# A change to a kernel

A Trainium2 kernel in raw Bass. Each change is traced through the code before it is run; then its result is given, and at the end why.

## The inputs

From the reference program:

~~~python
kernel_name = 'mk_recurrent_d1_jaxref_r4_ee35cf'
_drawn_inputs = setup_inputs
def setup_inputs(seed: int=0):
    np.random.seed(seed)
    _w = jnp.asarray
    def _L0_attn_setup():
        import jax, jax.numpy as jnp
        import numpy as np
        N_HEADS = 16
        ROPE_BASE = 10000.0
        def _rope(x):
            B, L, H, Dh = x.shape
            half = Dh // 2
            inv_freq = 1.0 / ROPE_BASE ** (jnp.arange(0, half, dtype=jnp.float32) / half)
            ang = jnp.arange(L, dtype=jnp.float32)[:, None] * inv_freq[None, :]
            cos = jnp.concatenate([jnp.cos(ang), jnp.cos(ang)], axis=-1).astype(x.dtype)
            sin = jnp.concatenate([jnp.sin(ang), jnp.sin(ang)], axis=-1).astype(x.dtype)
            cos = cos[None, :, None, :]
            sin = sin[None, :, None, :]
            x1, x2 = (x[..., :half], x[..., half:])
            rot = jnp.concatenate([-x2, x1], axis=-1)
            return x * cos + rot * sin
        key = jax.random.key(seed)
        k1, k2, k3 = jax.random.split(key, 3)
        B, L, D = (2, 512, 256)
        x = jax.random.normal(k1, (B, L, D), dtype=jnp.float32)
        w_qkv = jax.random.normal(k2, (3 * D, D), dtype=jnp.float32) * D ** (-0.5)
        w_out = jax.random.normal(k3, (D, D), dtype=jnp.float32) * D ** (-0.5)
        return {'x': x, 'w_qkv': w_qkv, 'w_out': w_out}
    _L0_attn_in = _L0_attn_setup()
    def _L0_ffn_setup():
        import jax, jax.numpy as jnp
        import numpy as np
        B, S, H, E, D = (4, 1024, 256, 8, 64)
        key = jax.random.key(seed)
        k0, k1, k2, k3, k4 = jax.random.split(key, 5)
        scale_h = 1.0 / np.sqrt(H)
        scale_d = 1.0 / np.sqrt(D)
        return {'x': jax.random.normal(k0, (B, S, H), dtype=jnp.float32), 'gate_w': jax.random.normal(k1, (E, H), dtype=jnp.float32) * scale_h, 'wg': jax.random.normal(k2, (E, H, D), dtype=jnp.float32) * scale_h, 'wu': jax.random.normal(k3, (E, H, D), dtype=jnp.float32) * scale_h, 'wd': jax.random.normal(k4, (E, D, H), dtype=jnp.float32) * scale_d}
    _L0_ffn_in = _L0_ffn_setup()
    _d = {'L0_attn_x': _L0_attn_in['x'], 'L0_attn_w_qkv': _L0_attn_in['w_qkv'], 'L0_attn_w_out': _L0_attn_in['w_out'], 'L0_ffn_gate_w': _L0_ffn_in['gate_w'], 'L0_ffn_wg': _L0_ffn_in['wg'], 'L0_ffn_wu': _L0_ffn_in['wu'], 'L0_ffn_wd': _L0_ffn_in['wd']}
    _x0 = _d['L0_attn_x']
    _d['L0_attn_x'] = jax.random.normal(jax.random.fold_in(jax.random.key(seed), 1), (2, 2048, 256), dtype=_x0.dtype)
    del _x0
    return _d
def setup_inputs(seed=0):
    import zlib
    import numpy as np
    out = dict(_drawn_inputs(seed))
    spreads = {}
    factors = {}
    for name, (base, spread) in spreads.items():
        noise = np.random.default_rng([zlib.crc32(name.encode()), seed]).standard_normal(out[name].shape)
        drawn = base * np.exp(spread * noise) if base else spread * noise
        out[name] = jnp.asarray(drawn.astype(out[name].dtype))
    for name, factor in factors.items():
        out[name] = (out[name] * factor).astype(out[name].dtype)
    return out
~~~

## The kernel

This version passes the check below. Parts that the changes do not touch are left out, as marked.

~~~python
import concourse.bass as bass
from concourse import mybir
from contextlib import ExitStack
def layer_kernel(nc, x_in, w_in, wout_in, wg_in, wu_in, wd_in, rope_in, ident_in, rank_in, out):
    F32, BF16, F32R = mybir.dt.float32, mybir.dt.bfloat16, mybir.dt.float32r
    ALU, ACT, AX = mybir.AluOpType, mybir.ActivationFunctionType, mybir.AxisListType
    B, L, D = 2, 2048, 256
    H, DH = 16, 16
    E, DE = 8, 64
    P = 128
    NT = B * L // P
    GT = 4
    NG = NT // GT
    W = GT * P
    KC = D // P
    KB = L // P
    XCUT = (0, GT, 2 * GT, 4 * GT, NT)
    LAG = 2
    EARLY = KB + 4
    NF = NT + E - 1
    ZR = 3
    FG = 3
    XR = 3
    SC = 14
    FB = 2
    QK = 2 * D
    VG = D + E
    NPART = 2
    KR = 3 * DH
    KS = KR + NPART
    ABASE = 64
    HM = 2 * KC
    NM = NPART * HM
    NH = B * H
    QT = L // W
    SCALE = DH ** -0.5
    EPS = 1e-5
    NC = B * KC
    NR = 4
    CP = NH // 2 // NC
    LOADS = 4
    CUTS = 4
    NBB = 3
    PVB = 3
    AB = 4
    AHEAD = KB + 5
    x_v = x_in.rearrange("b (t p) d -> p (b t) d", p=P)
    out_v = out.rearrange("b (t p) d -> p (b t) d", p=P)
    ctx = ExitStack()
    with ctx:
        def sb(name, shape, dt=F32):
            return ctx.enter_context(nc.sbuf_tensor(name, shape, dt))
        def sem(name):
            return ctx.enter_context(nc.semaphore(name))
        parts_d = nc.dram_tensor("parts_d", (NPART, 2, B * D, L), F32, kind="Internal").ap()
        onum_d = nc.dram_tensor("onum_d", (B * D, L), F32, kind="Internal").ap()
        orec_d = nc.dram_tensor("orec_d", (NH, L), F32, kind="Internal").ap()
        xs_d = nc.dram_tensor("xs_d", (NF * P, D), F32, kind="Internal").ap()
        ys_d = nc.dram_tensor("ys_d", (NF * P, D), F32, kind="Internal").ap()
        x_sb = sb("x_sb", [P, NT, D])
        v_sb = sb("v_sb", [P, NT, D])
        gate = sb("gate", [P, NT, D])
        rope = sb("rope", [P, NT, 3 * DH // 2])
        ident = sb("ident", [P, P])
        before_b = sb("before_b", [P, P], BF16)
        ones_b = sb("ones_b", [P, P], BF16)
        rank = sb("rank", [P, E])
        mean = sb("mean", [P, NT])
        rstd = sb("rstd", [P, NT])
        qs = [sb(f"qs{i}", [P, L]) for i in range(2)]
        ks = [sb(f"ks{i}", [P, L]) for i in range(2)]
        ARENA = 18800
        arena = sb("arena", [P, ARENA])
        at = [0]
        def cut(shape, dt=F32):
            n = 1
            for s in shape:
                n *= s
            words = n * (2 if dt == BF16 else 4) // 4
            flat = arena[:, at[0]:at[0] + words]
            at[0] += words
            assert at[0] <= ARENA
            if dt == BF16:
                flat = flat.bitcast(BF16)
            if len(shape) == 1:
                return flat
            names = "abcd"[:len(shape)]
            return flat.rearrange(f"p ({' '.join(names)}) -> p {' '.join(names)}", **dict(zip(names, shape)))
        w_sb = cut([KC, QK + VG])
        xnT = [cut([KC, W]) for _ in range(2)]
        qk_s = [cut([QK]) for _ in range(GT)]
        setup_at = at[0]
        stats = cut([NT, 6])
        tmp = cut([4, NT])
        at[0] = setup_at
        ra = [cut([QK]) for _ in range(2)]
        rb = [cut([QK]) for _ in range(2)]
        rq = [cut([QK]) for _ in range(2)]
        logits = cut([NT, E])
        GROUPS_END = at[0]
        at[0] = 0
        onum = cut([NC, L])
        orec = cut([L])
        HEADS_AT = at[0]
        assert HEADS_AT >= GROUPS_END
        at[0] = 0
# ... lines 107 to 116 left out
        at[0] = HEADS_AT
# ... lines 118 to 126 left out
        after_prob, at[0] = at[0], res_at
        res = [cut([2, D]) for _ in range(NR)]
        assert at[0] <= after_prob
        at[0] = after_prob
# ... lines 131 to 134 left out
        after_zeros, at[0] = at[0], zeros_at
# ... lines 136 to 143 left out
        at[0] = after_zeros
# ... lines 145 to 153 left out
        ps = ctx.enter_context(nc.psum_tensor("ps", [P, 8, 512], F32))
        def bank_b(i):
            return ps[:, i, :].bitcast(BF16)
        x_loaded = [sem(f"x_loaded{i}") for i in range(len(XCUT) - 1)]
        first_loaded = sem("first_loaded")
        weights_loaded = sem("weights_loaded")
        stats_done = sem("stats_done")
        dve_step = sem("dve_step")
        var_ready = sem("var_ready")
        std_ready = sem("std_ready")
        centered = sem("centered")
        xn_ready = sem("xn_ready")
        xt_done = sem("xt_done")
        xt_out = sem("xt_out")
        qkv_done = sem("qkv_done")
        qkv_out = sem("qkv_out")
        rotated = sem("rotated")
# ... lines 171 to 201 left out
        first_ones = sem("first_ones")
# ... lines 203 to 224 left out
        PSTORES = 16 * NPART * 2
        NW = 2
        NP = NH // 2
        BUSES = [[len(range((i - s) % NBB, KB * QT, NBB)) for i in range(NBB)] for s in range(2)]
        PAIR_BUSES = [BUSES[0][i] + BUSES[1][i] for i in range(NBB)]
        NB2 = KB // 2
        ENDT = KB // 2
        SETUP_STEPS = 14
        from_one = [*pv_done, *exp_done, *o_out, *o_stored, *a_reduced, *spread_in, *rec_stored]
        counters_set = sem("counters_set")
        def past(n):
            return n + 1
        def b_bank(s, kb, c):
            return (kb * QT + c + s) % NBB
        def b_before(pi, s, kb, c):
            bank = b_bank(s, kb, c)
            return pi * PAIR_BUSES[bank] + (s * BUSES[0][bank] + (kb * QT + c) // NBB)
        block = ctx.enter_context(nc.Block())
        def stack_loads(eng, head, qstack, kstack, base, done):
            rows = bass.ds(head * DH, DH)
            eng.dma_start(qstack[base:base + 2 * DH, :],
                          parts_d[0, 0, rows, :].unsqueeze(0).to_broadcast([2, DH, L])).then_inc(done, 16)
            eng.dma_start(qstack[base + 2 * DH:base + 3 * DH, :], parts_d[1, 0, rows, :]).then_inc(done, 16)
            eng.dma_start(kstack[base:base + 2 * DH, :], parts_d[:, 1, rows, :]).then_inc(done, 16)
            eng.dma_start(kstack[base + 2 * DH:base + 3 * DH, :], parts_d[0, 1, rows, :]).then_inc(done, 16)
        @block.sync
        def _(sp):
            for i, (lo, hi) in enumerate(zip(XCUT, XCUT[1:])):
                sp.dma_start(x_sb[:, lo:hi, :], x_v[:, lo:hi, :]).then_inc(x_loaded[i], 16)
            sp.wait_ge(counters_set, 1)
            def clear_rows(i):
                sp.wait_ge(pads_zeroed, 1)
                sp.dma_start(xs_d[i * ZR * P:(i + 1) * ZR * P, :].rearrange("(p z) d -> p z d", z=ZR),
                             zeros).then_inc(rows_zeroed, 16)
            for p in range(NT // 2):
                b, t = divmod(p, KB // 2)
                sp.wait_ge(pt_out, 2 * p + 2)
                for m in range(NPART * 2):
                    a, qk = divmod(m, 2)
                    sp.dma_start(parts_d[a, qk, b * D:(b + 1) * D, t * 2 * P:(t + 1) * 2 * P].rearrange(
                        "(c p) t -> p c t", p=P),
                        pst[p % 2][:, m * KC:(m + 1) * KC, :]).then_inc(parts_stored[p % 2], 16)
                if p == NT // 4 - 1:
                    for i in range(2):
                        sp.wait_ge(parts_stored[i], PSTORES * NT // 8)
                    sp.wait_ge(first_ones, 2)
                    stack_loads(sp, 0, qs[0], ks[0], ABASE, a_loaded[0])
                if p == NT // 4:
                    stack_loads(sp, 0, qs[0], ks[0], 0, loaded[0])
                if p == NT // 4 + 1:
                    stack_loads(sp, 1, qs[1], ks[1], ABASE, a_loaded[1])
                if p == NT // 4 + 2:
                    stack_loads(sp, 1, qs[1], ks[1], 0, loaded[1])
                if p < NF // ZR:
                    clear_rows(p)
            def load_a(head, s):
                stack_loads(sp, head, qs[s], ks[s], ABASE, a_loaded[s])
            def load(head, s):
                stack_loads(sp, head, qs[s], ks[s], 0, loaded[s])
            def shift(head, s):
                sp.wait_ge(mrow_ready, head + 1)
                for q in range(4):
                    sp.dma_start(qs[s][KR:KS, :].rearrange("a (t q i) -> a t q i", q=4, i=32)[:, :, q, :],
                                 mrow[32 * q:32 * (q + 1), :]).then_inc(shift_loaded[s], 16)
            def store_sums(head, s, pi):
                sp.wait_ge(o_out[s], past(pi + 1))
                sp.wait_ge(rec_stored[s], past(pi * 16))
                sp.dma_start(spread[s], osb[s][0:P:32, :]).then_inc(spread_in[s], 16)
                for c in range(QT):
                    sp.dma_start(onum_d[bass.ds(head * DH, DH), c * W:(c + 1) * W],
                                 osb[s][32 * c + 1:32 * c + 1 + DH, :]).then_inc(o_stored[s], 16)
            def store_inverse(head, s, pi):
                sp.wait_ge(rec_ready[s], pi + 1 + s)
                sp.dma_start(orec_d[bass.ds(head, 1), :].rearrange("h (c t) -> (h c) t", t=L // P),
                             spread[s]).then_inc(rec_stored[s], 16)
            def load_chunk(m, p0, p1):
                rows = slice(p0 * 2 * DH, p1 * 2 * DH)
                heads = slice((m * CP + p0) * 2, (m * CP + p1) * 2)
                if m:
                    sp.wait_ge(chunk_weighed, m)
                for s in range(2):
                    sp.wait_ge(o_stored[s], past(16 * QT * (m * CP + p1)))
                sp.dma_start(onum[rows, m, :], onum_d[m * P + rows.start:m * P + rows.stop, :]).then_inc(chunk_loaded, 16)
                for s in range(2):
                    sp.wait_ge(rec_stored[s], past(16 * (m * CP + p1)))
                src = orec_d[heads, :].unsqueeze(1).to_broadcast([(p1 - p0) * 2, DH, L])
                sp.dma_start(orec[rows, :], src).then_inc(chunk_loaded, 16)
            shift(0, 0)
            for i in range(2):
# ... lines 314 to 316 left out
            def load_sorted(g):
                if g >= XR:
                    sp.wait_ge(xs_turned, (g - XR + 1) * FG)
                sp.dma_start(xs[g % XR], xs_d[g * FG * P:(g + 1) * FG * P, :].rearrange(
                    "(z p) d -> p z d", p=P)).then_inc(xs_loaded[g % XR], 16)
            def store_sorted(g):
                sp.wait_ge(y_out, (g + 1) * FG)
                sp.dma_start(ys_d[g * FG * P:(g + 1) * FG * P, :].rearrange("(z p) d -> p z d", p=P),
                             ysb[g % XR]).then_inc(y_stored[g % XR], 16)
            def load_experts():
                sp.wait_ge(won_ready, 1)
                for k in range(KC):
                    for i, src in enumerate((wg_in, wu_in)):
                        sp.dma_start(wgu[:, k, :, i * DE:(i + 1) * DE],
                                     src[:, k, :].rearrange("p (e f) -> p e f", f=DE)).then_inc(expert_weights, 16)
                for i in range(2):
                    sp.dma_start(wd2[0:DE, :, :].rearrange("p (c i) d -> p c i d", i=2)[:, :, i, :],
                                 wd_in[i * DE:(i + 1) * DE, :, :]).then_inc(expert_weights, 16)
            def experts():
                sp.wait_ge(rows_sorted, 16 * NT)
                for g in range(XR):
                    load_sorted(g)
                for g in range(NF // FG):
                    if XR <= g + XR - 1 < NF // FG:
                        load_sorted(g + XR - 1)
                    store_sorted(g)
# ... lines 343 to 362 left out
            for m in range(NC):
# ... lines 364 to 366 left out
                if m == 0:
                    for i in range(XR):
                        sp.wait_ge(y_stored[i], 16 * len(range(i, NF // FG, XR)))
                if not peeled:
                    load_chunk(m, 0, CP)
# ... lines 372 to 376 left out
        def _(act):
            for dst, src in ((ident[:], ident_in), (w_sb, w_in)):
                act.dma_start(dst, src).then_inc(first_loaded, 16)
            for dst, src in ((rope[:], rope_in), (rank[:], rank_in)):
                act.dma_start(dst, src).then_inc(weights_loaded, 16)
            act.dma_start(wo_sb, wout_in).then_inc(wo_loaded, 16)
            act.wait_ge(counters_set, 1)
            act.wait_ge(var_ready, 1)
            nc.scalar.activation(tmp[:, 3, 0:GT], tmp[:, 2, 0:GT], ACT.Sqrt).then_inc(std_ready, 1)
            def xt_copy(n, i):
                act.wait_ge(xt_done, n * 2 + (i + 1))
                if n > 1:
                    act.wait_ge(qkv_done, (n - 1) * GT)
                nc.scalar.copy(xnT[n % 2][:, :, i * 2 * P:(i + 1) * 2 * P],
                               ps[:, 4, :].rearrange("p (k t) -> p k t", k=KC)).then_inc(xt_out, 1)
            def qkv_copy(t):
                o = 2 * (t % 2)
                act.wait_ge(qkv_done, t + 1)
                if t >= GT:
                    act.wait_ge(rotated, t - GT + 1)
                nc.scalar.copy(qk_s[t % GT], ps[:, o, :])
                nc.scalar.copy(v_sb[:, t:t + 1, :], ps[:, o + 1, 0:D].unsqueeze(1))
                nc.scalar.copy(logits[:, t, :], ps[:, o + 1, D:VG]).then_inc(qkv_out, 1)
            def high_part(t):
                p, half = divmod(t, 2)
                act.wait_ge(pt_done, t + 1)
                if p >= 2 and half == 0:
                    act.wait_ge(parts_stored[p % 2], p // 2 * PSTORES)
                nc.scalar.copy(pst[p % 2][:, 0:HM, half * P:(half + 1) * P].bitcast(F32R),
                               ps[:, 5, :].rearrange("p (m t) -> p m t", m=HM)).then_inc(hi_out, 1)
            xt_copy(0, 0)
            xt_copy(0, 1)
            act.wait_ge(var_ready, 2)
            nc.scalar.activation(tmp[:, 3, GT:NT], tmp[:, 2, GT:NT], ACT.Sqrt).then_inc(std_ready, 1)
            for t in range(NT):
                n, j = divmod(t, GT)
                qkv_copy(t)
                if j < 2 and n + 1 < NG:
                    xt_copy(n + 1, j)
                if t >= LAG:
                    high_part(t - LAG)
            for t in range(NT - LAG, NT):
                high_part(t)
            act.wait_ge(counts_done, 1)
            nc.scalar.copy(counts, ps[:, 0, 0:2 * E]).then_inc(counts_out, 1)
            for i in range(2):
                act.wait_ge(parts_stored[i], PSTORES * NT // 4)
            def turned_out(i):
                act.wait_ge(xs_turned, i + 1)
                nc.scalar.copy(xsT[i % 2], ps[:, AB, 0:D].rearrange("p (k t) -> p k t", k=KC)).then_inc(xs_out, 1)
            def experts():
                turned_out(0)
                for i in range(NF + 2):
                    if i < NF:
                        act.wait_ge(hid_done, i + 1)
                        if i >= 2:
                            act.wait_ge(inter_ready, i - 1)
                        nc.scalar.activation(hr[i % 2], ps[:, AB + 1, 0:DE], ACT.Relu).then_inc(relu_done, 1)
                    if i + 1 < NF:
                        turned_out(i + 1)
                    if i >= 2:
                        act.wait_ge(y_done, i - 1)
                        g, z = divmod(i - 2, FG)
                        if g >= XR and z == 0:
                            act.wait_ge(y_stored[g % XR], g // XR * 16)
                        nc.scalar.activation(ysb[g % XR][:, z, :], ps[:, AB + 3, 0:D], ACT.Silu).then_inc(y_out, 1)
                act.wait_ge(xs_out, NF)
                nc.scalar.activation(xsT[0][:, 0, 0:1], xsT[0][:, 0, 0:1], ACT.Exp)
            def sums_out(s, pi):
                act.wait_ge(pv_done[1], past(pi * KB + (s + 1) * NB2))
                act.wait_ge(spread_in[s], past(pi * 16))
                act.wait_ge(o_stored[s], past(pi * (16 * QT)))
                nc.scalar.copy(osb[s], ps[:, PVB, :]).then_inc(o_out[s], 1)
            def exps(pi, s, first):
                for kb in range(KB):
                    act.wait_ge(pv_done[kb % 2], past(pi * KB + (s * NB2 + kb // 2)))
                    for c in range(QT):
                        bank = b_bank(s, kb, c)
                        act.wait_ge(scored[bank], b_before(pi, s, kb, c) + 1)
                        nc.scalar.activation(prob[kb % 2][:, c * W:(c + 1) * W], ps[:, bank, :], ACT.Exp,
                                             scale=SCALE).then_inc(exp_done[bank], 1)
                        if kb == 0 and c == 2 and not first:
                            sums_out(1 - s, pi - 1 + s)
# ... lines 460 to 469 left out
            for b in range(B):
                for i in range(ENDT):
                    n = b * ENDT + i
                    act.wait_ge(res_ready[n % NR], n // NR + 1)
                    act.dma_start(out_v[:, 2 * n:2 * n + 2, :], res[n % NR]).then_inc(res_stored[n % NR], 16)
            for i in range(NR):
                act.wait_ge(res_stored[i], 16 * B * ENDT // NR)
        @block.vector
        def _(dve):
            base, count = [0], [0]
            def link(ins, wait=True):
                count[0] += 1
                ins.then_inc(dve_step, 1)
                if wait:
                    dve.wait_ge(dve_step, base[0] + count[0])
            def moments(k, pieces):
                ts = slice(XCUT[pieces[0]], XCUT[pieces[-1] + 1])
                for i in pieces:
                    dve.wait_ge(x_loaded[i], 16)
                    for t in range(XCUT[i], XCUT[i + 1]):
                        nc.vector.bn_stats(stats[:, t, :], x_sb[:, t, :]).then_inc(stats_done, 1)
                dve.wait_ge(stats_done, ts.stop)
                link(nc.vector.tensor_tensor(mean[:, ts], stats[:, ts, 1], stats[:, ts, 4], ALU.add))
                link(nc.vector.tensor_scalar(mean[:, ts], mean[:, ts], 0.5, None, ALU.mult))
                link(nc.vector.tensor_tensor(tmp[:, 0, ts], stats[:, ts, 1], stats[:, ts, 4], ALU.subtract))
                link(nc.vector.tensor_tensor(tmp[:, 0, ts], tmp[:, 0, ts], tmp[:, 0, ts], ALU.mult))
                link(nc.vector.tensor_tensor(tmp[:, 1, ts], stats[:, ts, 2], stats[:, ts, 5], ALU.add))
                link(nc.vector.tensor_scalar(tmp[:, 1, ts], tmp[:, 1, ts], 1.0 / D, EPS, ALU.mult, ALU.add))
                nc.vector.scalar_tensor_tensor(out=tmp[:, 2, ts], in0=tmp[:, 0, ts], scalar=0.25, in1=tmp[:, 1, ts],
                                               op0=ALU.mult, op1=ALU.add).then_inc(var_ready, 1)
                dve.wait_ge(std_ready, k + 1)
                link(nc.vector.reciprocal(rstd[:, ts], tmp[:, 3, ts]))
            dve.wait_ge(counters_set, 1)
            for i in range(2):
                nc.vector.memset(ks[i][32:64, :], -1.0).then_inc(first_ones, 1)
            dve.wait_ge(first_loaded, 16 * 2)
            moments(0, (0,))
            for j in range(GT):
                ins = nc.vector.tensor_scalar(gate[:, j, :], x_sb[:, j, :], mean[:, j:j + 1], rstd[:, j:j + 1],
                                              ALU.subtract, ALU.mult)
            ins.then_inc(xn_ready, 1)
            moments(1, (1, 2, 3))
            dve.wait_ge(weights_loaded, 16 * NW)
            def rotate(t):
                tab = rope[:, t:t + 1, :]
                hd = DH // 2
                dve.wait_ge(qkv_out, t + 1)
                q2 = qk_s[t % GT].rearrange("p (h d) -> p h d", d=hd)
                q4 = qk_s[t % GT].rearrange("p (h a d) -> p h a d", a=2, d=hd)
                u4 = ra[t % 2].rearrange("p (h d) -> p h d", d=hd)
                b4 = rb[t % 2].rearrange("p (h a d) -> p h a d", a=2, d=hd)
                if t >= 2:
                    dve.wait_ge(rope_done, t - 1)
                nc.vector.tensor_tensor(u4, q2, tab[:, :, 0:hd].to_broadcast([P, 2 * QK // DH, hd]), ALU.mult)
                nc.vector.tensor_tensor(b4[:, :, 0, :], q4[:, :, 1, :],
                                        tab[:, :, 2 * hd:3 * hd].to_broadcast([P, QK // DH, hd]), ALU.mult)
                nc.vector.tensor_tensor(b4[:, :, 1, :], q4[:, :, 0, :],
                                        tab[:, :, hd:2 * hd].to_broadcast([P, QK // DH, hd]), ALU.mult).then_inc(rotated, 1)
            def low_part(t):
                dve.wait_ge(hi_out, t + 1)
                p, half = divmod(t, 2)
                here = slice(half * P, (half + 1) * P)
                nc.vector.tensor_tensor(pst[p % 2][:, HM:NM, here].bitcast(F32R),
                                        ps[:, 5, :].rearrange("p (m t) -> p m t", m=HM),
                                        pst[p % 2][:, 0:HM, here], ALU.subtract).then_inc(pt_out, 1)
            def reduce_early(t, u):
                dve.wait_ge(a_scored[u], t + 1)
                nc.vector.tensor_reduce(most[0][:, t, u:u + 1], ps[:, 6:8, :], AX.XY, ALU.max).then_inc(a_reduced[u], 1)
            assert count[0] == SETUP_STEPS
            for t in range(NT):
                if t >= EARLY:
                    reduce_early(t - EARLY, 0)
                rotate(t)
                if t >= EARLY:
                    reduce_early(t - EARLY, 1)
                if t >= LAG:
                    low_part(t - LAG)
            for t in range(NT - LAG, NT):
                low_part(t)
            nc.vector.memset(spread[1], 1.0)
            def reduce(t, head_slot, tile, u):
                dve.wait_ge(a_scored[u], t + 1)
                nc.vector.tensor_reduce(most[head_slot][:, tile, u:u + 1], ps[:, AB + 2 * u:AB + 2 + 2 * u, :], AX.XY,
                                        ALU.max).then_inc(a_reduced[u], 1)
            def cut_maxima(k, head, head_slot, slot_before=None, uses=None):
                if k == 0:
                    for u in range(2):
                        dve.wait_ge(a_reduced[u], past(head * KB + KB))
                    link(nc.vector.tensor_reduce(best_m, most[head_slot], AX.X, ALU.max), wait=False)
                else:
                    dve.wait_ge(dve_step, base[0] + count[0])
                if k == 1:
                    link(nc.vector.tensor_copy(mpart[:, 0:KB].bitcast(F32R), best_m), wait=False)
# ... lines 563 to 569 left out
            routed = [0]
            def route(ins):
                routed[0] += 1
                ins.then_inc(route_step, 1)
                dve.wait_ge(route_step, routed[0])
            def choose():
                full = [P, NT, E]
                dve.wait_ge(rows_zeroed, 16 * (NF // ZR))
                route(nc.vector.tensor_reduce(best_l, logits, AX.X, ALU.max))
                route(nc.vector.tensor_tensor(hit, logits, best_l.unsqueeze(2).to_broadcast(full), ALU.is_equal))
                route(nc.vector.tensor_tensor(hit, hit, rank[:].unsqueeze(1).to_broadcast(full), ALU.mult))
                route(nc.vector.tensor_reduce(best_l, hit, AX.X, ALU.max))
                nc.vector.tensor_tensor(won, hit, best_l.unsqueeze(2).to_broadcast(full), ALU.is_equal).then_inc(won_ready, 1)
                nc.vector.memset(ends[0][:, 0:E], 0.0)
                route(nc.vector.memset(ends[1][:, 0:E], 0.0))
# ... lines 585 to 599 left out
                route(nc.vector.tensor_tensor(past_end, tile_no.unsqueeze(2).to_broadcast([P, NF, E]),
                                              end.unsqueeze(1).to_broadcast([P, NF, E]), ALU.is_ge))
                route(nc.vector.tensor_reduce(expert_f, past_end, AX.X, ALU.add))
                route(nc.vector.tensor_scalar(expert_f, expert_f, float(E - 1), None, ALU.min))
                nc.vector.tensor_copy(expert, expert_f).then_inc(expert_ready, 1)
            choose()
            for t in range(NT - EARLY, KB):
                for u in range(2):
                    reduce(t, 0, t, u)
            base[0], count[0] = SETUP_STEPS, 0
            for k in range(CUTS):
                cut_maxima(k, 0, 0)
            for t in range(KB, AHEAD):
# ... lines 613 to 615 left out
            def invert(s, n):
                dve.wait_ge(spread_in[s], past(n * 16))
                nc.vector.reciprocal(spread[s], spread[s]).then_inc(rec_ready[s], 1)
# ... lines 619 to 630 left out
            def pair(pi, last_pair):
                for s in range(2):
                    for kb in range(KB):
                        step(pi, last_pair, s, kb)
            def experts():
                for i in range(NF + 1):
                    if i < NF:
                        dve.wait_ge(relu_done, i + 1)
                        nc.vector.tensor_tensor(hu[i % 2], hr[i % 2], ps[:, AB + 1, DE:2 * DE], ALU.mult).then_inc(hu_ready, 1)
                        dve.wait_ge(hu_ready, i + 1)
                        if i == 0:
# ... lines 642 to 644 left out
                        nc.vector.tensor_tensor(inter[i % 2][:, 0:DE], hu[i % 2], hr[i % 2],
                                                ALU.mult).then_inc(inter_ready, 1)
                    if i >= 1:
                        dve.wait_ge(inter_turned, i)
# ... lines 649 to 665 left out
            for b in range(B):
                for i in range(ENDT):
                    n = b * ENDT + i
                    if n == ENDT - 2:
                        dve.wait_ge(chunk_loaded, 16 * 2 * (NC + 1))
                        for t in range(QT):
                            sl = onum[:, NC - 1, t * W:(t + 1) * W]
                            nc.vector.tensor_tensor(sl, sl, orec[:, t * W:(t + 1) * W], ALU.mult).then_inc(normed, 1)
                    if n == 0:
                        dve.wait_ge(gate_ready, 16 * NT)
# ... lines 676 to 683 left out
        def _(pool):
            for counter in from_one:
                pool.sem_inc(counter, 1)
            pool.sem_inc(counters_set, 1)
            def step(ins):
                done[0] += 1
                ins.then_inc(pool_step, 1)
                pool.wait_ge(pool_step, done[0])
            done = [0]
            TT = nc.gpsimd.tensor_tensor
# ... lines 694 to 697 left out
            nc.gpsimd.iota(tile_no, [[1, NF]], base=0, channel_multiplier=0, allow_small_or_imprecise_dtypes=True)
            for i in range(2):
                nc.gpsimd.memset(held[i][:, 0:KB, :], 0.0)
            for s in range(2):
                ins = nc.gpsimd.memset(vst[s], 1.0)
            ins.then_inc(consts_ready, 1)
            pool.wait_ge(dve_step, SETUP_STEPS)
            def normal(n):
                tiles = slice(n * GT, (n + 1) * GT)
                TT(gate[:, tiles, :], x_sb[:, tiles, :], mean[:, tiles].unsqueeze(2).to_broadcast([P, GT, D]),
                   ALU.subtract).then_inc(centered, 1)
                pool.wait_ge(centered, n)
                TT(gate[:, tiles, :], gate[:, tiles, :], rstd[:, tiles].unsqueeze(2).to_broadcast([P, GT, D]),
                   ALU.mult).then_inc(xn_ready, 1)
            def add_turned(t):
                pool.wait_ge(rotated, t + 1)
                if t >= 2:
                    pool.wait_ge(pt_done, t - 1)
                TT(rq[t % 2], ra[t % 2], rb[t % 2], ALU.add).then_inc(rope_done, 1)
            normal(1)
            normal(2)
            for t in range(NT):
                add_turned(t)
                n, j = divmod(t, GT)
                if j == 2 and n + 3 < NG:
                    normal(n + 3)
            def route():
                pool.wait_ge(won_ready, 1)
                d, i = 1, 0
                while d < NT:
                    if d == 1:
                        step(nc.gpsimd.tensor_copy(held[1][:, KB:, :], won))
                        i = 1
                    a, b = held[i], held[1 - i]
                    step(TT(b[:, KB:, :], a[:, KB:, :], a[:, KB - d:KB - d + NT, :], ALU.add))
                    i, d = 1 - i, 2 * d
                so_far = held[i]
                nc.gpsimd.tensor_copy(own_b, so_far[:, KB + NT - 1, :]).then_inc(own_ready, 1)
                return so_far
            def place(so_far):
                pool.wait_ge(off_ready, 1)
                full = [P, NT, E]
                step(TT(hit, so_far[:, KB:, :], off.unsqueeze(1).to_broadcast(full), ALU.add))
                step(TT(hit, hit, won, ALU.mult))
                for n in (4, 2):
                    step(TT(hit[:, :, 0:n], hit[:, :, 0:n], hit[:, :, n:2 * n], ALU.add))
                step(TT(pos_f.unsqueeze(2), hit[:, :, 0:1], hit[:, :, 1:2], ALU.add))
                step(nc.gpsimd.tensor_copy(pos, pos_f))
                pool.wait_ge(rows_zeroed, 16 * (NF // ZR))
                pool.wait_ge(xn_ready, NG)
            def scatter(lo, hi):
                for t in range(lo, hi):
                    if t:
                        pool.wait_ge(rows_sorted, 16 * t)
                    nc.gpsimd.indirect_dma_start(xs_d, bass.IndirectOffsetOnAxis(ap=pos[:, t:t + 1], axis=0),
                                                 gate[:, t, :], None).then_inc(rows_sorted, 16)
            def collect(lo, hi):
                if lo == 0:
                    for i in range(XR):
                        pool.wait_ge(y_stored[i], 16 * len(range(i, NF // FG, XR)))
                    pool.wait_ge(rows_sorted, 16 * NT)
                for t in range(lo, hi):
                    if t:
                        pool.wait_ge(gate_ready, 16 * t)
                    nc.gpsimd.indirect_dma_start(gate[:, t, :], None, ys_d,
                                                 bass.IndirectOffsetOnAxis(ap=pos[:, t:t + 1], axis=0)).then_inc(gate_ready, 16)
            def stage(b, j, s, pi):
                pool.wait_ge(o_out[s], past(pi))
                h = j * 2 + s
                pool.wait_ge(consts_ready, 1)
                nc.gpsimd.tensor_copy(vst[s][:, :, 1:1 + DH],
                                      v_sb[:, b * KB:(b + 1) * KB, bass.ds(h * DH, DH)]).then_inc(v_staged[s], 1)
            def weigh(m):
                pool.wait_ge(chunk_loaded, 16 * 2 * (m + 1))
                nc.gpsimd.tensor_tensor(onum[:, m, :], onum[:, m, :], orec, ALU.mult).then_inc(chunk_weighed, 1)
# ... lines 773 to 804 left out
        def _(pe):
            pe.wait_ge(counters_set, 1)
            pe.wait_ge(first_loaded, 16 * 2)
            def turn_x(n, i):
                pe.wait_ge(xn_ready, n + 1)
                if n or i:
                    pe.wait_ge(xt_out, n * 2 + i)
                for j in range(2 * i, 2 * i + 2):
                    for k in range(KC):
                        last = nc.tensor.transpose(ps[:, 4, (2 * k + j % 2) * P:(2 * k + j % 2 + 1) * P],
                                                   gate[:, n * GT + j, k * P:(k + 1) * P], ident[:])
                last.then_inc(xt_done, 1)
            def qkv(t):
# ... lines 818 to 828 left out
                last.then_inc(qkv_done, 1)
            def turn_q(t):
                pe.wait_ge(rope_done, t + 1)
                if t:
                    pe.wait_ge(pt_out, t)
                for q in range(HM):
                    last = nc.tensor.transpose(ps[:, 5, q * P:(q + 1) * P], rq[t % 2][:, q * P:(q + 1) * P], ident[:])
                last.then_inc(pt_done, 1)
            def score_early(t, u):
                if u:
                    pe.wait_ge(a_reduced[0], past(t + 1))
                elif t:
                    pe.wait_ge(a_reduced[1], past(t))
                else:
                    pe.wait_ge(a_loaded[0], 16 * LOADS)
                for h in range(2):
                    last = nc.tensor.matmul(ps[:, 6 + h, :], qs[0][ABASE:ABASE + KR, t * P:(t + 1) * P].bitcast(F32R),
                                            ks[0][ABASE:ABASE + KR, (2 * u + h) * W:(2 * u + h + 1) * W].bitcast(F32R),
                                            start=True, stop=True)
                last.then_inc(a_scored[u], 1)
# ... lines 849 to 855 left out
                if j < 2 and n + 1 < NG:
                    turn_x(n + 1, j)
                if t >= LAG:
                    turn_q(t - LAG)
                if t >= EARLY:
                    score_early(t - EARLY, 1)
            for t in range(NT - LAG, NT):
                turn_q(t)
            def score_a(t, head_slot, tile, c):
                u, half = divmod(c, 2)
                if half == 0:
                    pe.wait_ge(a_reduced[u], past(t))
                ins = nc.tensor.matmul(ps[:, AB + c, :], qs[head_slot][ABASE:ABASE + KR, tile * P:(tile + 1) * P].bitcast(F32R),
                                       ks[head_slot][ABASE:ABASE + KR, c * W:(c + 1) * W].bitcast(F32R), start=True, stop=True)
                if half:
                    ins.then_inc(a_scored[u], 1)
            def score(pi, s, kb, c):
                bank = b_bank(s, kb, c)
                pe.wait_ge(exp_done[bank], past(b_before(pi, s, kb, c)))
                nc.tensor.matmul(ps[:, bank, :], ks[s][0:KS, kb * P:(kb + 1) * P].bitcast(F32R),
                                 qs[s][0:KS, c * W:(c + 1) * W].bitcast(F32R), start=True, stop=True).then_inc(scored[bank], 1)
            def weigh_values(pi, s, kb):
                if kb == 0:
                    pe.wait_ge(v_staged[s], pi + 1)
                    pe.wait_ge(o_out[1 - s], past(pi + s))
                for c in range(1, QT):
                    pe.wait_ge(exp_done[b_bank(s, kb, c)], past(b_before(pi, s, kb, c) + 1))
                for c in range(QT):
                    last = nc.tensor.matmul(ps[32 * c:32 * (c + 1), PVB, :], vst[s][:, kb, :],
                                            prob[kb % 2][:, c * W:(c + 1) * W],
                                            start=(kb == 0), stop=(kb == KB - 1))
                last.then_inc(pv_done[kb % 2], 1)
            pe.wait_ge(pt_out, NT)
            pe.wait_ge(qkv_out, NT)
            for t in range(NT - EARLY, AHEAD):
                if t == KB:
                    pe.wait_ge(a_loaded[1], 16 * LOADS)
                for c in range(QT):
                    score_a(t, t // KB, t % KB, c)
            pe.wait_ge(own_ready, 1)
            nc.tensor.matmul(ps[:, 0, 0:E], before_b[:], own_b, start=True, stop=True)
            nc.tensor.matmul(ps[:, 0, E:2 * E], ones_b[:], own_b, start=True, stop=True).then_inc(counts_done, 1)
            pe.wait_ge(counts_out, 1)
            pe.wait_ge(loaded[0], 16 * LOADS)
            pe.wait_ge(shift_loaded[0], 64)
            for c in range(QT - 1):
                score(0, 0, 0, c)
            def pair(pi, last_pair):
                for s in range(2):
                    for kb in range(KB):
# ... lines 906 to 911 left out
                        if with_a and ahead % KB == 0:
                            pe.wait_ge(a_loaded[a_slot], (pi + 2) * (16 * LOADS))
                        for c in range(QT):
                            if c == 0:
                                score(pi, s, kb, QT - 1)
                            elif with_b:
                                if c == 1 and kb == KB - 1:
                                    pe.wait_ge(loaded[b_slot], (pi + 1 + s) * (16 * LOADS))
                                    pe.wait_ge(shift_loaded[b_slot], (pi + 1 + s) * 64)
                                score(b_pi, b_slot, (kb + 1) % KB, c - 1)
# ... lines 922 to 924 left out
            def turn_sorted(i):
                g, z = divmod(i, FG)
                if z == 0:
                    pe.wait_ge(xs_loaded[g % XR], (g // XR + 1) * 16)
                if i:
                    pe.wait_ge(xs_out, i)
                for k in range(KC):
                    last = nc.tensor.transpose(ps[:, AB, k * P:(k + 1) * P], xs[g % XR][:, z, k * P:(k + 1) * P], ident[:])
                last.then_inc(xs_turned, 1)
# ... lines 934 to 994 left out
def kernel(L0_attn_x, L0_attn_w_qkv, L0_attn_w_out, L0_ffn_gate_w, L0_ffn_wg, L0_ffn_wu, L0_ffn_wd):
# ... lines 996 to 999 left out
    def rows(a):
        return np.ascontiguousarray(a.reshape(-1, 128, a.shape[-1]).transpose(1, 0, 2))
# ... lines 1002 to 1007 left out
    arrays = {
# ... lines 1009 to 1014 left out
        "rope": np.tile(rows(table), (1, x.shape[0], 1)),
        "ident": np.eye(128, dtype=np.float32),
        "rank": np.tile(np.arange(e, 0, -1, dtype=np.float32), (128, 1)),
# ... lines 1018 to 1020 left out
    for name, a in arrays.items():
        feed[f"in_{name}"] = a
        args.append(nc.dram_tensor(f"in_{name}", a.shape, mybir.dt.from_np(a.dtype), kind="ExternalInput").ap())
    args.append(nc.dram_tensor("out", x.shape, mybir.dt.float32, kind="ExternalOutput").ap())
# ... lines 1025 to 1028 left out
~~~

## The check

Each version is built for the chip and then run in the instruction-level simulator with its race detector on. The run must end, and the outputs must be finite and agree with the reference within bounds. A version can fail by a data race, a semaphore race, a deadlock, NaN or inf, wrong values, a read of memory that it has not written, or a refusal by the build. The simulator fills memory that was never written with NaN and refuses most reads of bytes that still belong to an earlier tile.

## Change 1, to the kernel above

~~~diff
--- before.py
+++ after.py
@@ -38,7 +38,7 @@
     NC = B * KC
     NR = 4
     CP = NH // 2 // NC
-    LOADS = 4
+    LOADS = 6
     CUTS = 4
     NBB = 3
     PVB = 3
@@ -67,6 +67,7 @@
         rank = sb("rank", [P, E])
         mean = sb("mean", [P, NT])
         rstd = sb("rstd", [P, NT])
+        shift_x = sb("shift_x", [P, NT])
         qs = [sb(f"qs{i}", [P, L]) for i in range(2)]
         ks = [sb(f"ks{i}", [P, L]) for i in range(2)]
         ARENA = 18800
@@ -89,10 +90,8 @@
         w_sb = cut([KC, QK + VG])
         xnT = [cut([KC, W]) for _ in range(2)]
         qk_s = [cut([QK]) for _ in range(GT)]
-        setup_at = at[0]
         stats = cut([NT, 6])
         tmp = cut([4, NT])
-        at[0] = setup_at
         ra = [cut([QK]) for _ in range(2)]
         rb = [cut([QK]) for _ in range(2)]
         rq = [cut([QK]) for _ in range(2)]
@@ -161,7 +160,7 @@
         dve_step = sem("dve_step")
         var_ready = sem("var_ready")
         std_ready = sem("std_ready")
-        centered = sem("centered")
+        norm_ready = sem("norm_ready")
         xn_ready = sem("xn_ready")
         xt_done = sem("xt_done")
         xt_out = sem("xt_out")
@@ -229,7 +228,7 @@
         PAIR_BUSES = [BUSES[0][i] + BUSES[1][i] for i in range(NBB)]
         NB2 = KB // 2
         ENDT = KB // 2
-        SETUP_STEPS = 14
+        SETUP_STEPS = 7 * (len(XCUT) - 1)
         from_one = [*pv_done, *exp_done, *o_out, *o_stored, *a_reduced, *spread_in, *rec_stored]
         counters_set = sem("counters_set")
         def past(n):
@@ -242,11 +241,10 @@
         block = ctx.enter_context(nc.Block())
         def stack_loads(eng, head, qstack, kstack, base, done):
             rows = bass.ds(head * DH, DH)
-            eng.dma_start(qstack[base:base + 2 * DH, :],
-                          parts_d[0, 0, rows, :].unsqueeze(0).to_broadcast([2, DH, L])).then_inc(done, 16)
-            eng.dma_start(qstack[base + 2 * DH:base + 3 * DH, :], parts_d[1, 0, rows, :]).then_inc(done, 16)
-            eng.dma_start(kstack[base:base + 2 * DH, :], parts_d[:, 1, rows, :]).then_inc(done, 16)
-            eng.dma_start(kstack[base + 2 * DH:base + 3 * DH, :], parts_d[0, 1, rows, :]).then_inc(done, 16)
+            for i, (q_part, k_part) in enumerate(((0, 0), (0, 1), (1, 0))):
+                at = base + i * DH
+                eng.dma_start(qstack[at:at + DH, :], parts_d[q_part, 0, rows, :]).then_inc(done, 16)
+                eng.dma_start(kstack[at:at + DH, :], parts_d[k_part, 1, rows, :]).then_inc(done, 16)
         @block.sync
         def _(sp):
             for i, (lo, hi) in enumerate(zip(XCUT, XCUT[1:])):
@@ -264,6 +262,8 @@
                     sp.dma_start(parts_d[a, qk, b * D:(b + 1) * D, t * 2 * P:(t + 1) * 2 * P].rearrange(
                         "(c p) t -> p c t", p=P),
                         pst[p % 2][:, m * KC:(m + 1) * KC, :]).then_inc(parts_stored[p % 2], 16)
+                for i in range(2 * p, min(2 * p + 2, NF // ZR)):
+                    clear_rows(i)
                 if p == NT // 4 - 1:
                     for i in range(2):
                         sp.wait_ge(parts_stored[i], PSTORES * NT // 8)
@@ -275,8 +275,6 @@
                     stack_loads(sp, 1, qs[1], ks[1], ABASE, a_loaded[1])
                 if p == NT // 4 + 2:
                     stack_loads(sp, 1, qs[1], ks[1], 0, loaded[1])
-                if p < NF // ZR:
-                    clear_rows(p)
             def load_a(head, s):
                 stack_loads(sp, head, qs[s], ks[s], ABASE, a_loaded[s])
             def load(head, s):
@@ -380,9 +378,21 @@
             for dst, src in ((rope[:], rope_in), (rank[:], rank_in)):
                 act.dma_start(dst, src).then_inc(weights_loaded, 16)
             act.dma_start(wo_sb, wout_in).then_inc(wo_loaded, 16)
+            def root(k):
+                ts = slice(XCUT[k], XCUT[k + 1])
+                act.wait_ge(var_ready, k + 1)
+                nc.scalar.activation(tmp[:, 3, ts], tmp[:, 2, ts], ACT.Sqrt).then_inc(std_ready, 1)
+            def normal(t):
+                if t % GT == 0:
+                    act.wait_ge(norm_ready, max(k for k in range(len(XCUT) - 1) if XCUT[k] <= t) + 1)
+                ins = nc.scalar.activation(gate[:, t, :], x_sb[:, t, :], ACT.Identity, bias=shift_x[:, t:t + 1],
+                                           scale=rstd[:, t:t + 1])
+                if t % GT == GT - 1:
+                    ins.then_inc(xn_ready, 1)
             act.wait_ge(counters_set, 1)
-            act.wait_ge(var_ready, 1)
-            nc.scalar.activation(tmp[:, 3, 0:GT], tmp[:, 2, 0:GT], ACT.Sqrt).then_inc(std_ready, 1)
+            act.wait_ge(first_ones, 1)
+            nc.scalar.activation(tmp[32:64, 3, 0:1], ks[0][32:64, 0:1], ACT.Sqrt, scale=0.0)
+            root(0)
             def xt_copy(n, i):
                 act.wait_ge(xt_done, n * 2 + (i + 1))
                 if n > 1:
@@ -406,17 +416,24 @@
                                ps[:, 5, :].rearrange("p (m t) -> p m t", m=HM)).then_inc(hi_out, 1)
             xt_copy(0, 0)
             xt_copy(0, 1)
-            act.wait_ge(var_ready, 2)
-            nc.scalar.activation(tmp[:, 3, GT:NT], tmp[:, 2, GT:NT], ACT.Sqrt).then_inc(std_ready, 1)
+            root(1)
+            for t in range(GT, 2 * GT):
+                normal(t)
+            root(2)
             for t in range(NT):
                 n, j = divmod(t, GT)
                 qkv_copy(t)
                 if j < 2 and n + 1 < NG:
                     xt_copy(n + 1, j)
+                if t == 2 * GT - 1:
+                    root(3)
+                if t + 2 * GT < NT:
+                    normal(t + 2 * GT)
                 if t >= LAG:
                     high_part(t - LAG)
             for t in range(NT - LAG, NT):
                 high_part(t)
+            nc.scalar.activation(tmp[:, 3, 0:1], tmp[:, 3, 0:1], ACT.Exp, scale=0.0)
             act.wait_ge(counts_done, 1)
             nc.scalar.copy(counts, ps[:, 0, 0:2 * E]).then_inc(counts_out, 1)
             for i in range(2):
@@ -482,12 +499,11 @@
                 ins.then_inc(dve_step, 1)
                 if wait:
                     dve.wait_ge(dve_step, base[0] + count[0])
-            def moments(k, pieces):
-                ts = slice(XCUT[pieces[0]], XCUT[pieces[-1] + 1])
-                for i in pieces:
-                    dve.wait_ge(x_loaded[i], 16)
-                    for t in range(XCUT[i], XCUT[i + 1]):
-                        nc.vector.bn_stats(stats[:, t, :], x_sb[:, t, :]).then_inc(stats_done, 1)
+            def statistics(lo, hi):
+                for t in range(lo, hi):
+                    nc.vector.bn_stats(stats[:, t, :], x_sb[:, t, :]).then_inc(stats_done, 1)
+            def moments(k):
+                ts = slice(XCUT[k], XCUT[k + 1])
                 dve.wait_ge(stats_done, ts.stop)
                 link(nc.vector.tensor_tensor(mean[:, ts], stats[:, ts, 1], stats[:, ts, 4], ALU.add))
                 link(nc.vector.tensor_scalar(mean[:, ts], mean[:, ts], 0.5, None, ALU.mult))
@@ -497,18 +513,30 @@
                 link(nc.vector.tensor_scalar(tmp[:, 1, ts], tmp[:, 1, ts], 1.0 / D, EPS, ALU.mult, ALU.add))
                 nc.vector.scalar_tensor_tensor(out=tmp[:, 2, ts], in0=tmp[:, 0, ts], scalar=0.25, in1=tmp[:, 1, ts],
                                                op0=ALU.mult, op1=ALU.add).then_inc(var_ready, 1)
+            def inverse(k):
+                ts = slice(XCUT[k], XCUT[k + 1])
                 dve.wait_ge(std_ready, k + 1)
                 link(nc.vector.reciprocal(rstd[:, ts], tmp[:, 3, ts]))
+                nc.vector.scalar_tensor_tensor(out=shift_x[:, ts], in0=mean[:, ts], scalar=-1.0, in1=rstd[:, ts],
+                                               op0=ALU.mult, op1=ALU.mult).then_inc(norm_ready, 1)
             dve.wait_ge(counters_set, 1)
             for i in range(2):
                 nc.vector.memset(ks[i][32:64, :], -1.0).then_inc(first_ones, 1)
-            dve.wait_ge(first_loaded, 16 * 2)
-            moments(0, (0,))
-            for j in range(GT):
-                ins = nc.vector.tensor_scalar(gate[:, j, :], x_sb[:, j, :], mean[:, j:j + 1], rstd[:, j:j + 1],
-                                              ALU.subtract, ALU.mult)
-            ins.then_inc(xn_ready, 1)
-            moments(1, (1, 2, 3))
+            for k in range(2):
+                dve.wait_ge(x_loaded[k], 16)
+                statistics(XCUT[k], XCUT[k + 1])
+                moments(k)
+                inverse(k)
+                if k == 0:
+                    for j in range(GT):
+                        ins = nc.vector.tensor_scalar(gate[:, j, :], x_sb[:, j, :], mean[:, j:j + 1], rstd[:, j:j + 1],
+                                                      ALU.subtract, ALU.mult)
+                    ins.then_inc(xn_ready, 1)
+            dve.wait_ge(x_loaded[2], 16)
+            statistics(XCUT[2], XCUT[3])
+            moments(2)
+            inverse(2)
+            dve.wait_ge(x_loaded[3], 16)
             dve.wait_ge(weights_loaded, 16 * NW)
             def rotate(t):
                 tab = rope[:, t:t + 1, :]
@@ -535,7 +563,6 @@
             def reduce_early(t, u):
                 dve.wait_ge(a_scored[u], t + 1)
                 nc.vector.tensor_reduce(most[0][:, t, u:u + 1], ps[:, 6:8, :], AX.XY, ALU.max).then_inc(a_reduced[u], 1)
-            assert count[0] == SETUP_STEPS
             for t in range(NT):
                 if t >= EARLY:
                     reduce_early(t - EARLY, 0)
@@ -544,8 +571,16 @@
                     reduce_early(t - EARLY, 1)
                 if t >= LAG:
                     low_part(t - LAG)
-            for t in range(NT - LAG, NT):
-                low_part(t)
+                if t < 2 * GT:
+                    statistics(XCUT[3] + 2 * t, XCUT[3] + 2 * t + 2)
+                if t == 2 * GT - 1:
+                    moments(3)
+                    inverse(3)
+                    assert count[0] == SETUP_STEPS
+            for t in range(NT, NT + LAG):
+                reduce_early(t - EARLY, 0)
+                low_part(t - LAG)
+                reduce_early(t - EARLY, 1)
             nc.vector.memset(spread[1], 1.0)
             def reduce(t, head_slot, tile, u):
                 dve.wait_ge(a_scored[u], t + 1)
@@ -603,7 +638,7 @@
                 route(nc.vector.tensor_scalar(expert_f, expert_f, float(E - 1), None, ALU.min))
                 nc.vector.tensor_copy(expert, expert_f).then_inc(expert_ready, 1)
             choose()
-            for t in range(NT - EARLY, KB):
+            for t in range(NT + LAG - EARLY, KB):
                 for u in range(2):
                     reduce(t, 0, t, u)
             base[0], count[0] = SETUP_STEPS, 0
@@ -701,26 +736,13 @@
             for s in range(2):
                 ins = nc.gpsimd.memset(vst[s], 1.0)
             ins.then_inc(consts_ready, 1)
-            pool.wait_ge(dve_step, SETUP_STEPS)
-            def normal(n):
-                tiles = slice(n * GT, (n + 1) * GT)
-                TT(gate[:, tiles, :], x_sb[:, tiles, :], mean[:, tiles].unsqueeze(2).to_broadcast([P, GT, D]),
-                   ALU.subtract).then_inc(centered, 1)
-                pool.wait_ge(centered, n)
-                TT(gate[:, tiles, :], gate[:, tiles, :], rstd[:, tiles].unsqueeze(2).to_broadcast([P, GT, D]),
-                   ALU.mult).then_inc(xn_ready, 1)
             def add_turned(t):
                 pool.wait_ge(rotated, t + 1)
                 if t >= 2:
                     pool.wait_ge(pt_done, t - 1)
                 TT(rq[t % 2], ra[t % 2], rb[t % 2], ALU.add).then_inc(rope_done, 1)
-            normal(1)
-            normal(2)
             for t in range(NT):
                 add_turned(t)
-                n, j = divmod(t, GT)
-                if j == 2 and n + 3 < NG:
-                    normal(n + 3)
             def route():
                 pool.wait_ge(won_ready, 1)
                 d, i = 1, 0
@@ -859,8 +881,10 @@
                     turn_q(t - LAG)
                 if t >= EARLY:
                     score_early(t - EARLY, 1)
-            for t in range(NT - LAG, NT):
-                turn_q(t)
+            for t in range(NT, NT + LAG):
+                score_early(t - EARLY, 0)
+                turn_q(t - LAG)
+                score_early(t - EARLY, 1)
             def score_a(t, head_slot, tile, c):
                 u, half = divmod(c, 2)
                 if half == 0:
@@ -887,7 +911,7 @@
                 last.then_inc(pv_done[kb % 2], 1)
             pe.wait_ge(pt_out, NT)
             pe.wait_ge(qkv_out, NT)
-            for t in range(NT - EARLY, AHEAD):
+            for t in range(NT + LAG - EARLY, AHEAD):
                 if t == KB:
                     pe.wait_ge(a_loaded[1], 16 * LOADS)
                 for c in range(QT):
~~~

### Trace

1. The hunks in order.
 - `LOADS` 4 to 6.
 - New tensor `shift_x` [P, NT].
 - `stats` and `tmp` no longer share bytes with `ra`.
 - `centered` becomes `norm_ready`.
 - `SETUP_STEPS` 14 to 28.
 - `stack_loads`: four DMAs become six.
 - SP: `clear_rows` moves up, two per trip.
 - ACT: new `root`, `normal`, a dummy Sqrt and a dummy Exp; `root(3)` and `normal(t + 8)` enter the main loop before `high_part`.
 - DVE: `moments` splits into `statistics`, `moments`, `inverse`; piece 3 enters the main loop after `low_part`; the tail gains `reduce_early`.
 - Pool: both normalising passes leave.
 - PE: the tail gains `score_early`; the `score_a` loop starts at NT + LAG - EARLY.

2. Space. In words, `w_sb` 1552, `xnT` 2048, `qk_s` 2048, `stats` 192, `tmp` 128, `ra`/`rb`/`rq` 3072 and `logits` 256 give GROUPS_END = 9296. HEADS_AT is 4*2048 + 2048 = 10240, so `assert HEADS_AT >= GROUPS_END` holds. Printed tensors per partition: three of 32768, `rope` 3072, `ident` 512, two of 256, `rank` 32, `mean`/`rstd` 256, `qs`/`ks` 32768, arena 75200, in all 210656; `shift_x` adds 128, giving 210784. About 208 KiB (212992) is usable, so the printed tensors fit.

3. `stack_loads`. The pairs ((0,0),(0,1),(1,0)) put q parts 0,0,1 and k parts 0,1,0 at rows base, base+16, base+32, which is what the four old DMAs wrote. Six increments of 16 meet 16 * LOADS = 96. The local name `at` shadows the outer list only inside the function. Same bytes, matching count.

4. `clear_rows`. NF // ZR = 39 // 3 = 13. Trips p = 0..5 clear 0..11, p = 6 clears 12, and later ranges are empty. Thirteen stores meet `16 * (NF // ZR)`.

5. Dummy Sqrt. It reads `ks[0][32:64, 0:1]` after `first_ones` reaches 1, which the first memset gives; sqrt(-1.0 * 0.0) is a zero, not NaN. It writes `tmp[32:64, 3, 0:1]`, which `root(0)` writes next on the same engine with no ACT completion wait between. Could that be flagged? The Trainium skill calls the ScalarE queue strict FIFO; both writes come from that queue in order and no other engine reads before `std_ready`. This leaves a small doubt only.

6. Setup pieces, k = 0, 1. DVE runs `statistics`, `moments(k)` (var_ready k+1), then `inverse(k)` waits std_ready k+1. ACT runs `root(0)` before `xt_copy(0, 0)`, and k = 0 asks nothing of PE. DVE then writes gate tiles 0..3 and raises xn_ready to 1, so PE can turn them. ACT follows with `root(1)`, `normal(4..7)` (norm_ready 2, xn_ready to 2) and `root(2)`. DVE reaches `moments(2)` with no wait on ACT beyond std_ready 2. This stretch advances. `rstd` is waited on through `link`, `shift_x` through norm_ready, and x_sb through the x_loaded wait that precedes each.

7. `normal` indices in the loop. At t = 0 the call is `normal(8)`, where XCUT[2] = 8 <= 8 gives k = 2 and norm_ready >= 3, met once `root(2)` has run. At t = 4, `normal(12)` also asks for 3. At t = 8, `normal(16)` asks for 4, which needs `inverse(3)`. So piece 3 must pass between ACT and DVE at t = 7.

8. Does the exchange at t = 7 close? ACT in trip 7, in code order: `qkv_copy(7)` raises qkv_out to 8; n = 1, j = 3, so no `xt_copy`; `if t == 2 * GT - 1: root(3)`, whose first line of effect is `act.wait_ge(var_ready, k + 1)`, that is var_ready >= 4; then `normal(15)`; then `high_part(t - LAG)` = `high_part(5)`, which raises hi_out. Earlier trips t = 2..6 ran `high_part(0..4)`, so hi_out can be only 5 when ACT stands at `root(3)`.

9. DVE in trip 7: `rotate(7)` waits qkv_out >= 8, which is met, and rope_done >= 6, which Pool supplies from earlier rotations. Then `if t >= LAG: low_part(t - LAG)` is `low_part(5)`, beginning `dve.wait_ge(hi_out, t + 1)`, that is hi_out >= 6. Only after it come `statistics(XCUT[3] + 14, XCUT[3] + 16)`, tiles 30 and 31, and `moments(3)`.

10. Who else could raise either counter? var_ready is raised only in `moments`, once per piece; pieces 0, 1, 2 leave it at 3, and the fourth comes from `moments(3)` behind the DVE wait. hi_out is raised only in `high_part`, and the sixth is behind ACT's `root(3)`. Neither counter is in `from_one`, so neither starts at 1. The unprinted ACT and DVE lines come later in those streams than this loop. Each engine has one instruction stream, so a blocked wait holds everything after it. ACT waits for var_ready 4, which DVE issues after hi_out 6, which ACT issues after var_ready 4. The cycle is complete at fixed trip numbers and does not depend on timing.

11. Could an earlier trip avoid it? The trip t = 6 pair is healthy: ACT runs `normal(14)` and then `high_part(4)`; DVE's `low_part(4)` waits hi_out >= 5. So both engines arrive at trip 7 and stop there. PE then waits on xn_ready 4 in `turn_x(3, 0)`, Pool on later `rotated`, SP on pt_out.

12. Remaining places, briefly. SETUP_STEPS: seven links per piece (six in `moments`, one in `inverse`) times four is 28, matching the moved assert. Tail: NT + LAG - EARLY = 14, so `score_early` and `reduce_early` cover t = 0..13 and both later loops start at 14. Pool's removed `pool.wait_ge(dve_step, SETUP_STEPS)` ordered its reads of `mean` and `rstd`, now gone; `add_turned` keeps its own `rotated` wait. The dummy Exp on `tmp[:, 3, 0:1]` comes after DVE's reciprocal has read those bytes, ordered by norm_ready.

13. Weighing. The same-queue write pair of step 5 is at most a doubt. The cycle of steps 8 to 10 is certain on every schedule and falls early in the run. The forecast is that the run stops with ACT held in `root(3)` and DVE in `low_part(5)`.

Verdict before the run: it deadlocks (chance of passing: 3 in 100).

### Result

The version failed with a data race.

~~~text
RaceCondition: Single-core race (core 0)
WRITE(arena) without proper synchronization with prior op WRITE(arena) which is Activation instruction #6, but this WRITE is only synchronized with Activation instructions through #0.
Prior Instruction I-1247 : ACT Activation wait:S[first_ones]>=1 out=[dt.float32@arena_set+607536:[[18800, 32], [1, 1]]] in=[dt.float32@ks0_set+65536:[[2048, 32], [1, 1]], 0, 0, 0] func=ActivationFunctionType.Sqrt 
Current Instruction I-1249 : ACT Activation wait:S[var_ready]>=1 out=[dt.float32@arena_set+5936:[[18800, 128], [1, 4]]] in=[dt.float32@arena_set+5904:[[18800, 128], [1, 4]], 0, 1, 0] func=ActivationFunctionType.Sqrt  update:S[std_ready]++1
~~~

## Trying a fix

The current instruction is `root(0)`: its Sqrt writes `tmp[:, 3, 0:4]`, arena columns 5936 to 5939 on 128 partitions. Prior I-1247 is the dummy Sqrt, ACT instruction #6, which wrote column 5936 on partitions 32 to 63. `root(0)` waits only for `var_ready`, whose DVE producer has observed no completion of #6, and queue order is not completion. The added dummy line sets it off. A repair needs an output that is rewritten only after a known completion: column NT - 1 is rewritten by `root(3)`, after DVE has waited for `std_ready`. Steps 8 to 10 found a separate deadlock; `high_part` must precede `root(3)`. The dummy Exp also follows the last `hi_out`, so likely reuse of its arena bytes could miss it; it belongs before the tail.

~~~diff
--- before.py
+++ after.py
@@ -392,5 +392,5 @@
             act.wait_ge(counters_set, 1)
             act.wait_ge(first_ones, 1)
-            nc.scalar.activation(tmp[32:64, 3, 0:1], ks[0][32:64, 0:1], ACT.Sqrt, scale=0.0)
+            nc.scalar.activation(tmp[32:64, 3, NT - 1:NT], ks[0][32:64, 0:1], ACT.Sqrt, scale=0.0)
             root(0)
             def xt_copy(n, i):
@@ -426,13 +426,13 @@
                 if j < 2 and n + 1 < NG:
                     xt_copy(n + 1, j)
+                if t >= LAG:
+                    high_part(t - LAG)
                 if t == 2 * GT - 1:
                     root(3)
                 if t + 2 * GT < NT:
                     normal(t + 2 * GT)
-                if t >= LAG:
-                    high_part(t - LAG)
+            nc.scalar.activation(tmp[:, 3, 0:1], tmp[:, 3, 0:1], ACT.Exp, scale=0.0)
             for t in range(NT - LAG, NT):
                 high_part(t)
-            nc.scalar.activation(tmp[:, 3, 0:1], tmp[:, 3, 0:1], ACT.Exp, scale=0.0)
             act.wait_ge(counts_done, 1)
             nc.scalar.copy(counts, ps[:, 0, 0:2 * E]).then_inc(counts_out, 1)
~~~

The dummy write now reaches `root(3)` through `std_ready` and `var_ready`. In trip 7, `high_part(5)` supplies `hi_out` 6 before ACT waits for `var_ready` 4, so DVE can finish piece 3. The Exp is covered by the final `hi_out` increments. No count or space total changes. The remaining risk is the moved `logits` and separate `stats` and `tmp` against arena tiles in left-out lines, or another hidden race; the printed waits look complete. Chance of passing: 81 in 100.

The patched version passed the check.

The run confirms that the patched version passes; it was not run on a chip. Moving the dummy Sqrt's output to column NT - 1 cures the race without a new wait. It is not the only repair, as "A repair needs" suggests: an increment on the dummy Sqrt and a wait for it before `root(0)` would order the two writes as well. The `high_part` move answers the traced cycle, which no run showed. The Exp move rests on a guess at left-out lines, and the pass does not show it was needed. Given up: from trip LAG on, `normal` now queues behind `high_part`, and so does `root(3)` in trip 7.

## Why change 1 failed

Issue order on the ACT queue does not count as completion for this checker: a second ACT write to the same bytes needs a wait that reaches back to an increment at or after the first, or an explicit drain between them. TensorE is different: the matmuls of `weigh_values` add into one bank from one `kb` to the next with no wait on `pv_done` between them, and that version passes. Before the change ACT wrote row 3 of `tmp` twice, in the disjoint columns `0:GT` and `GT:NT`, so no such wait was needed.

On a chip the harm is unclear. The Trainium skill calls the ScalarE queue strict FIFO, but its measured same-engine hazards are reads after writes; it does not settle two overlapping writes.

The trace in hindsight. Step 5 had the exact pair and dropped it: "both writes come from that queue in order", leaving "a small doubt only". It took strict FIFO for completion order. The kernel's own `link`, which on DVE increments `dve_step` and by default waits for it between dependent operations, shows that queue order is not relied on there. Step 13 then ranked a stop at trip 7 above a pair met at the start of the ACT stream.

The cycle in steps 8 to 10 does follow from the printed lines. The patched version issues `high_part` first, so it lacks that cycle. No run shows the hang.

Step 12 closed the dummy Exp by DVE's read alone. It did not ask whether ACT's own earlier write, `root(0)`, had finished; that one is covered, since `std_ready` reaches DVE and returns through `norm_ready`.

To carry over. When a change adds an instruction, even a dummy whose result nobody uses, check its output bytes against the earlier and later writes and reads of them, those of the same engine included. On ACT, look for an increment and a wait between two writes, directly or through another engine: this checker does not accept the order of the ACT queue as completion.
